# A change to a kernel

A Trainium2 kernel in raw Bass. Each change is traced through the code before it is run; then its result is given, and at the end why.

## The inputs

The reference program's inputs, by name, type and shape:

~~~text
L0_attn_x: float32 [16, 256, 128]
L0_attn_W_theta: float32 [32, 128]
L0_attn_W_phi: float32 [32, 128]
L0_attn_W_g: float32 [128, 128]
L0_ffn_w1_w: float32 [512, 128]
L0_ffn_w1_s: float32 [512]
L0_ffn_w2_w: float32 [512, 128]
L0_ffn_w2_s: float32 [512]
L0_ffn_h1_w: float32 [512, 512]
L0_ffn_h1_s: float32 [512]
L0_ffn_h2_w: float32 [512, 512]
L0_ffn_h2_s: float32 [512]
L0_ffn_w3_w: float32 [128, 512]
L0_ffn_w3_s: float32 [128]
L1_attn_W_Q: float32 [128, 128]
L1_attn_W_K: float32 [128, 128]
L1_attn_W_V: float32 [128, 128]
L1_attn_W_O: float32 [128, 128]
L1_ffn_Wr: float32 [8, 128]
L1_ffn_A: float32 [8, 64, 128]
L1_ffn_Bw: float32 [8, 128, 64]
~~~

## The kernel

This version passes the check below. Parts that the changes do not touch are left out, as marked.

~~~python
from contextlib import ExitStack
from dataclasses import dataclass, field
import numpy as np
import concourse.bass as bass
from concourse import mybir
F32 = mybir.dt.float32
F32R = mybir.dt.float32r
BF16 = mybir.dt.bfloat16
ALU = mybir.AluOpType
ACT = mybir.ActivationFunctionType
AX = mybir.AxisListType.X
NB = 16
S = 256
D = 128
HID = 512
NC = 8
TC = 512
NH = 16
DHEAD = 8
EPS = 1e-5
NEG = -1.0e30
SCALE = float(1.0 / np.sqrt(np.float32(DHEAD)))
PARTS = [(0, 1024), (1024, 3072), (3072, 5632)]
# ... lines 24 to 36 left out
    i: int = 0
    x: int = 0
    emptied: list = field(default_factory=list)
    emptied2: list = field(default_factory=list)
    given: object = None
    src: object = None
    at: dict = field(default_factory=dict)
    done: float = 0.0
TAKES = {
    "weights": [("V", 3.0)], "scan": [("A", 2.0)], "second_parts": [("V", 0.4)], "flag": [("P", 0.1), ("V", 0.1)],
    "mark": [("P", 1.0)], "stat": [("V", 2.1)], "power": [("G", 1.9)], "norm": [("V", 1.0), ("G", 1.8)], "norm_a": [("A", 1.6)],
    "xtf": [("P", 0.5), ("A", 0.6), ("V", 0.7)], "xta": [("P", 0.5), ("A", 0.6)], "xtp": [("P", 0.5), ("A", 0.6)],
    "up": [("P", 0.95)], "silu": [("A", 0.65)], "mul": [("V", 0.75)], "split": [("A", 0.6), ("V", 0.69)],
    "hid": [("P", 0.93)], "gelu": [("A", 0.65)], "down": [("P", 0.93)], "y": [("A", 0.6)],
    "back": [("P", 0.5), ("V", 0.75)], "theta": [("P", 1.0), ("A", 0.6)], "phi": [("P", 0.6), ("A", 0.45)],
    "pg": [("P", 0.5), ("A", 0.35)], "att0": [("P", 1.1), ("V", 0.7)],
    "logit": [("P", 0.6), ("V", 2.3)], "tanh": [("A", 0.25)], "gate": [("V", 0.4)], "scale": [("G", 3.4)],
    "mix": [("P", 2.3), ("V", 0.5)], "expert": [("P", 1.1), ("V", 0.7)], "qk": [("P", 1.0), ("V", 0.7)],
    "turned": [("G", 1.4)], "cast0": [("A", 0.62), ("S", 1.0), ("D", 6.0)], "rest0": [("G", 1.3)],
    "cast1": [("A", 0.62), ("S", 1.0), ("D", 6.0)], "rest1": [("G", 1.3), ("S", 1.0), ("D", 6.0)],
    "reloc": [("S", 2.0), ("D", 6.0)], "value": [("P", 1.0), ("A", 0.6)], "vexp": [("A", 0.4)],
    "ones": [("G", 3.0)],
    "pass1": [("P", 0.5), ("V", 0.95)], "peak": [("V", 0.6)],
    "max_out": [("P", 0.25), ("V", 0.3), ("S", 1.0), ("D", 2.6)],
    "pass2": [("P", 0.32), ("A", 0.7), ("G", 0.65)], "weigh": [("P", 0.95), ("A", 0.38)],
    "ot_out": [("S", 0.5), ("D", 5.0)], "vl_in": [("S", 0.9), ("D", 5.0)], "recip": [("V", 1.75)],
    "norm_out": [("G", 0.75)], "proj": [("P", 0.6), ("V", 0.45)], "store": [("S", 0.5)],
}
KINDS = {"up": "r", "hid": "r", "down": "r", "pass1": "h", "pass2": "h"}
TABLES = {"silu": "silu", "gelu": "gelu", "pass2": "exp"}
WAKE = 0.15
AHEAD = 0.0
KEPT = 4
QUEUED = 1.5
LEAD = 14
QUEUE = [(0, 0), (0, 1), (0, 2)] + [(p, c - 3 * p) for c in range(3, NC) for p in (0, 1)] + [(1, 5), (1, 6), (1, 7)]
class Ring:
    def __init__(self, ids):
        self.ids, self.i = list(ids), -1
        self.free = {k: [] for k in self.ids}
    def get(self, order):
        while True:
            for k in range(len(self.ids)):
                i = self.ids[(self.i + 1 + k) % len(self.ids)]
                free = self.free[i]
                if free is not None and order.left(free) <= order.clock["P"] + AHEAD:
                    self.i = self.ids.index(i)
                    self.free[i] = None
                    return i, free
            yield
class Order:
    def __init__(self):
        self.steps, self.count = [], {}
        self.clock = dict.fromkeys("PVAGS", 0.0)
# ... lines 91 to 93 left out
        self.gr = Ring(range(3))
# ... lines 95 to 108 left out
        self.first = None
        self.turn = {"prep": 0, "reloc": 0, "peaks": 0, "probs": 0}
        self.qfree = [None] * KEPT
        self.vfree = [None] * KEPT
        self.otfree = [[], []]
        self.vcfree = [[], []]
        self.hmfree = []
        self.pbfree = [[], [], [], []]
        self.outs = [0] * NC
        self.scaled = 0
        self.table = self.pe = ""
        self.lay()
    def put(self, name, **k):
        n = self.count.get(name, 0)
        self.count[name] = n + 1
        st = Step(name, n, **k)
        self.steps.append(st)
        src = list(st.src) if isinstance(st.src, (list, tuple)) else [st.src]
        if name in ("hid", "down"):
            src = src[st.x:st.x + 2]
        t = max([s.at["A"] if s.name in ("cast0", "cast1") else s.done for s in src if s is not None] + [self.left(st.emptied), 0.0 if name == "pass2" else self.left(st.emptied2)])
        for eng, us in TAKES[name]:
            if eng == "D":
                t += us
                continue
            if eng == "P":
                kind = KINDS.get(name, "f")
                us += 0.08 * (kind != self.pe)
                self.pe = kind
            if eng == "A" and name in TABLES:
                us += 1.3 * (TABLES[name] != self.table)
                self.table = TABLES[name]
            if eng == "A" and name == "tanh" and self.table == "silu":
                us += 1.3
                self.table = "gelu"
            s0 = max(t, self.clock[eng])
            self.note(eng, s0, s0 + us, name)
            st.at[eng] = self.clock[eng] = s0 + us
            t = st.at[eng] + WAKE
        st.done = t
        return st
    def note(self, eng, a, z, name):
        pass
    def left(self, steps):
        return max([s.at["A"] if s.name == "pass2" else s.at["P"] + 0.5 if s.name == "logit" else s.done
                    for s in steps or []] + [0.0])
    def add(self, prio, job):
        self.jobs.append((prio, len(self.steps), job))
    def run(self):
        while self.jobs:
            n = len(self.steps)
            self.jobs.sort(key=lambda j: (j[0]() if callable(j[0]) else j[0], j[1]))
            for j in list(self.jobs):
                if next(j[2], "end") == "end":
                    self.jobs.remove(j)
                if len(self.steps) > n:
                    break
            else:
                self.clock["P"] += 0.1
    def until(self, t):
        while self.clock["P"] + AHEAD < t:
            yield
    def single(self):
        while True:
            ok = [b for b in range(6) if self.bank[b] is not None and self.left(self.bank[b]) <= self.clock["P"] + AHEAD]
            if ok:
                b = min(ok, key=lambda b: self.left(self.bank[b]))
                free, self.bank[b] = self.bank[b], None
                return b, free
            yield
    def pair(self, eng):
        while True:
            for b in (4, 2, 0):
                if self.clock[eng] < self.clock["P"] + QUEUED and self.bank[b] is not None and self.bank[b + 1] is not None and self.left(self.bank[b] + self.bank[b + 1]) <= self.clock["P"] + AHEAD:
                    return b
            yield
    def layer_norm(self, kind, c, src):
        i, free = yield from self.lnr.get(self)
        st = self.put("stat", kind=kind, c=c, i=i, emptied=free, src=src)
        yield from self.until(st.done - 0.5)
        st = self.put("power", kind=kind, c=c, i=i, x=self.scaled, src=st)
        self.scaled += kind == "n"
        yield from self.until(st.done - 0.5)
        nm = self.put("norm_a" if kind == "n" else "norm", kind=kind, c=c, i=i, src=st)
        yield from self.until(nm.done)
        return i, nm
    def feed(self, s, box):
        p, c = box["ffn"]
        while p and c not in self.l0_done:
            yield
        i, nm = yield from self.layer_norm("f", c, None)
        b, free = yield from self.sr.get(self)
        xt = self.put("xtf", c=c, s=s, i=i, b=b, emptied=free, src=nm)
        self.lnr.free[i] = [xt]
        self.sr.free[b] = [xt]
        box["xt"] = xt
    def next_feed(self, s):
        if not self.queue:
            return None
        box = {"ffn": self.queue.pop(0)}
        self.add(1, self.feed(s, box))
        return box
    def stream(self, s):
        box = self.next_feed(s)
        while box:
            p, c = box["ffn"]
            first = (p, c) == QUEUE[0]
            while "xt" not in box:
                yield
            xt = box["xt"]
            yield from self.until(xt.done)
            parts, last = [], None
            for j in range(4):
                b, free = yield from self.single()
                b2, free2 = yield from self.single()
                mm = self.put("up", c=c, j=j, s=s, b=b, b2=b2, emptied=free, emptied2=free2, src=xt)
                g, gfree = yield from self.gr.get(self)
                si = self.put("silu", c=c, j=j, b=b, i=g, emptied=gfree, src=mm)
                h = self.put("mul", c=c, j=j, b=b2, i=g, src=si)
                self.bank[b], self.bank[b2] = [si], [h]
                if last is not None:
                    parts.append(self.put("split", c=c, j=j - 1, s=s, g=0, i=last.i, src=last))
                    self.gr.free[last.i] = [parts[-1]]
                last = h
                if first and j < 2:
                    self.put("weights", j=1 + j)
# ... lines 235 to 272 left out
    def ending(self, p, c, b, mm):
        _, free = yield from self.yr.get(self)
        y = self.put("y", c=c, b=b, src=mm, emptied=free)
        self.bank[b] = [y]
        yield from self.until(y.done)
        b, free = yield from self.sr.get(self)
        bk = self.put("back", c=c, b=b, emptied=free, src=y)
        self.sr.free[b] = [bk]
        self.yr.free[0] = [bk]
        self.add(2, self.first_moe(c, bk) if p else self.attn0(c, bk))
    def normed_T(self, kind, c, src):
        yield from self.until(src.done - 0.5)
        i, nm = yield from self.layer_norm(kind, c, src)
        x, xfree = yield from self.xtr.get(self)
        b, free = yield from self.sr.get(self)
        xt = self.put("xta", c=c, i=i, x=x, b=b, emptied=free, emptied2=xfree, src=nm)
        self.lnr.free[i] = [xt]
        self.sr.free[b] = [xt]
        yield from self.until(xt.done)
        return x, xt
    def attn0(self, c, src):
# ... lines 294 to 314 left out
        self.l0_done.add(c)
    def moe(self, c, src, kind):
        x, xt = yield from self.normed_T(kind, c, src)
        n, nfree = yield from self.moer.get(self)
# ... lines 319 to 327 left out
        _, gfree = yield from self.gar.get(self)
# ... lines 329 to 337 left out
        self.xtr.free[x] = [o]
        self.moer.free[n] = [o]
        self.sr.free[b] = [o]
        return o
    def first_moe(self, c, src):
        o = yield from self.moe(c, src, "m")
        yield from self.prepare(c, o)
    def prepare(self, c, src):
        sr = self.sr
        yield from self.until(src.done - 0.5)
        i, nm = yield from self.layer_norm("p", c, src)
        x, xfree = yield from self.xpr.get(self)
        b, free = yield from sr.get(self)
        xt = self.put("xtp", c=c, i=i, x=x, b=b, emptied=free, emptied2=xfree, src=nm)
        self.lnr.free[i] = [xt]
        sr.free[b] = [xt]
        yield from self.until(xt.done)
        while self.turn["prep"] != c:
            yield
        yield from self.rope.get(self)
        a = None
        for side in (1, 0):
            for n in range(2):
                if a is not None:
                    yield from self.until(a.at["G"] - 1.0)
                b, free = yield from sr.get(self)
                mm = self.put("qk", c=c, g=side, j=n, x=x, b=b, emptied=free, src=xt)
                sr.free[b] = [mm]
                yield
            a = self.put("turned", c=c, g=side, src=mm)
            for cast, rest in (("cast0", "rest0"), ("cast1", "rest1")):
                yield from self.until(a.done - 0.3)
                a = self.put(cast, c=c, g=side, src=a)
                a = self.put(rest, c=c, g=side, src=a)
        self.rope.free[0] = []
        self.turn["prep"] += 1
        b, free = yield from sr.get(self)
        va = self.put("value", c=c, x=x, b=b, emptied=free)
        sr.free[b] = [va]
        self.xpr.free[x] = [va]
        for h in range(2):
            self.add(6, self.attend(2 * c + h, a, va))
    def opening(self):
        for n in range(KEPT):
            m = 1 if n < 3 else 2
            while len(self.dead) < m:
                yield
            yield from self.until(self.dead[m - 1].done)
            self.qfree[n] = self.vfree[n] = [self.put("ones", i=n, x=m, src=self.dead[m - 1])]
    def attend(self, u, prep, va):
        while self.turn["reloc"] != u or self.qfree[u % KEPT] is None:
            yield
# ... lines 390 to 399 left out
    def lead(self):
        return 5.5 if self.count.get("pass1", 0) < self.count.get("pass2", 0) + LEAD else 6.5
    def peaks(self, u, rl):
        while self.turn["peaks"] != u:
            yield
        yield from self.until(rl.done)
        for i in range(8):
            k = yield from self.pair("V")
            p1 = self.put("pass1", u=u, g=i, src=rl, b=k, emptied=self.bank[k] + self.bank[k + 1])
            self.bank[k] = self.bank[k + 1] = [p1]
            yield
        self.turn["peaks"] += 1
        self.add(3.5, self.maxima(u, p1))
    def maxima(self, u, p1):
        yield from self.until(p1.done - 0.3)
        pk = self.put("peak", u=u, src=p1, emptied=self.hmfree)
        yield from self.until(pk.done)
        b, free = yield from self.sr.get(self)
        mx = self.put("max_out", u=u, b=b, emptied=free, src=pk)
        self.hmfree = [mx]
        self.sr.free[b] = [mx]
        yield from self.until(mx.done)
        self.add(6, self.probs(u, mx))
    def probs(self, u, mx):
# ... lines 424 to 446 left out
        self.add(5, self.fin(u, self.last_weigh))
    def weigh(self, u, g):
        b, free = yield from self.sr.get(self)
        w = self.put("weigh", u=u, g=g, b=b, emptied=free, emptied2=self.otfree[u % 2])
        self.sr.free[b] = [w]
        self.pbfree[2 * g % 4] = self.pbfree[2 * g % 4 + 1] = [w]
        self.last_weigh = w
# ... lines 454 to 464 left out
        on = self.put("norm_out", u=u, src=rc)
# ... lines 466 to 475 left out
    def lay(self):
        self.put("weights", j=0)
        self.add(3, self.stream(0))
        self.add(3, self.stream(1))
        self.add(4, self.opening())
        self.run()
class Once:
    def __init__(self, e, seen=None):
        self.e, self.seen = e, dict(seen or {})
    def wait_ge(self, sem, n):
        if n > 0 and self.seen.get(id(sem), 0) < n:
            self.e.wait_ge(sem, n)
            self.seen[id(sem)] = n
def build(nc, I, out):
    order = Order()
    with ExitStack() as ctx:
        def sb(name, shape, dt=F32):
            return ctx.enter_context(nc.sbuf_tensor(name, shape, dt))
        def sem(name):
            return ctx.enter_context(nc.semaphore(name))
        X = sb("X", [128, 32, D])
        IDN = sb("IDN", [128, 128])
        IDB = sb("IDB", [128, 128], BF16)
        IM = sb("IM", [128, 2, 128], BF16)
        MK = sb("MK", [128, 2, 2, 128], BF16)
        SC = sb("SC", [128, 17])
        TH = sb("TH", [128, 32])
        PG = sb("PG", [128, 160])
        WR = sb("WR", [128, 8])
        AE = sb("AE", [128, 4, 128])
        BT = sb("BT", [128, 4, 128])
        WQ = sb("WQ", [128, 5, 128])
        WO = sb("WO", [128, 128])
        TRI = sb("TRI", [128, 8, 8])
        COS = sb("COS", [128, S])
        SIN = sb("SIN", [128, S])
        MHALF = sb("MHALF", [128, 4])
        ST = sb("ST", [128, 3, 4, 6])
        MV = sb("MV", [128, 3, 4, 2])
        VE = sb("VE", [128, 3, 4])
        RS = sb("RS", [128, 3, 4])
        NR = sb("NR", [128, 3, 4])
        XN = sb("XN", [128, 3, 4, 128])
        XT = sb("XT", [128, 2, TC])
        LG = sb("LG", [128, 2, 2, 8])
        CP = sb("CP", [128, 2, 8, 8])
        CQ = sb("CQ", [128, 2, 8, 8])
        RK = sb("RK", [128, 2, 8])
        SM = sb("SM", [128, 4, 2, 8])
        MXS = sb("MXS", [128, 2])
        GS = sb("GS", [128, 2, 2, 4])
        GA = sb("GA", [128, 8, 128])
        WB = sb("WB", [128, 2, 2, 128])
        FL = sb("FL", [128, 3])
        FS = sb("FS", [128, 4])
        FI = sb("FI", [1, 1], mybir.dt.int32)
        Y = sb("Y", [128, TC])
        THT = sb("THT", [32, TC])
        PH = sb("PH", [128, 4, 160])
        MM = sb("MM", [32, 2, 128])
        XP = sb("XP", [128, 2, TC])
        RA = sb("RA", [128, 2, TC])
        MX = sb("MX", [128, 2, 3, NH])
        HM = sb("HM", [128, 2, 2, NH], BF16)
        MT = sb("MT", [32, 2, S], BF16)
        def staged(stack, name, shape, dt=F32):
            return stack.enter_context(nc.sbuf_tensor(name, shape, dt))
# ... lines 543 to 545 left out
        VS = sb("VS", [128, 32, 128])
        CB = sb("CB", [128, 2, 3, TC], BF16)
        first = ExitStack()
        XH, XL, PH_, PL_ = {}, {}, {}, {}
# ... lines 550 to 555 left out
        G = staged(first, "G", [128, 3, TC])
        WH = staged(first, "WH", [128, 5632], F32R)
        WL = staged(first, "WL", [128, 5632], F32R)
        first.close()
        QS, KS, VA = {}, {}, {}
# ... lines 561 to 564 left out
        PB = sb("PB", [128, 4, 3, 2, 128])
        OT = [sb(f"OT{n}", [128, 4, S]) for n in range(2)]
        VC = sb("VC", [128, 2, S])
        LC = sb("LC", [128, 2, S])
        PSA = ctx.enter_context(nc.psum_tensor("PSA", [128, 8, 512], F32))
        DQ = nc.dram_tensor("dq", [NB, 6, 2, 8, 8, S], BF16)
        DKK = nc.dram_tensor("dk", [NB, 6, 2, 8, 8, S], BF16)
        DO = nc.dram_tensor("do", [NB, 4, 32, 4, S], F32)
# ... lines 573 to 582 left out
        p_logit, p_mix, p_expert, p_xtp, p_qk = (sem(n) for n in ("p_logit", "p_mix", "p_expert", "p_xtp", "p_qk"))
        p_value, p_max, p_pass1, p_pass2, p_weigh = (
            sem(n) for n in ("p_value", "p_max", "p_pass1", "p_pass2", "p_weigh"))
        p_proj, p_flag = sem("p_proj"), sem("p_flag")
        a_xh, a_silu, a_gelu, a_hi, a_y, a_wh = (sem(n) for n in ("a_xh", "a_silu", "a_gelu", "a_hi", "a_y", "a_wh"))
        a_xn, a_xt, a_theta, a_phi, a_pg, a_tanh = (
            sem(n) for n in ("a_xn", "a_xt", "a_theta", "a_phi", "a_pg", "a_tanh"))
        a_xp, a_value, a_vexp, a_prob, a_ot, a_scan, a_cast = (
            sem(n) for n in ("a_xp", "a_value", "a_vexp", "a_prob", "a_ot", "a_scan", "a_cast"))
        v_stat, v_xn, v_xl, v_h, v_lo, v_x = (sem(n) for n in ("v_stat", "v_xn", "v_xl", "v_h", "v_lo", "v_x"))
        v_wh, v_wl, v_sec, v_flag = (sem(n) for n in ("v_wh", "v_wl", "v_sec", "v_flag"))
        v_lg, v_rank, v_gs, v_wb = (sem(n) for n in ("v_lg", "v_rank", "v_gs", "v_wb"))
        v_turn, v_mx, v_peak, v_mt, v_rc = (sem(n) for n in ("v_turn", "v_mx", "v_peak", "v_mt", "v_rc"))
        g_c, g_rs, g_nr, g_xn, g_ones, g_ga, g_turn, g_rest, g_sel, g_on = (
            sem(n) for n in ("g_c", "g_rs", "g_nr", "g_xn", "g_ones", "g_ga", "g_turn", "g_rest", "g_sel", "g_on"))
        xin = I["x"].rearrange("b (c p) d -> p (b c) d", p=128)
        xout = out.rearrange("b (c p) d -> p (b c) d", p=128)
        n_w4 = 11 * 16
        n_dk = 6 * 16
        def bank(i):
            return PSA[:, i, :]
        def chunk(c):
            return X[:, 4 * c:4 * c + 4, :].rearrange("p a d -> p (a d)")
        def cut(t, k):
            return t[:, TC * k:TC * k + TC]
        nth_down, k = {}, 0
        for st in order.steps:
# ... lines 610 to 613 left out
        for st in order.steps:
# ... lines 615 to 618 left out
        def emptied(w, steps):
            for st in steps:
                m = st.n + 1
                if st.name == "xtf":
                    w.wait_ge(v_xl, m)
                elif st.name == "xta":
                    w.wait_ge(a_xt, m)
# ... lines 626 to 629 left out
                elif st.name == "mul":
                    w.wait_ge(v_h, m)
                elif st.name == "split":
                    w.wait_ge(v_lo, m)
                elif st.name == "y":
                    w.wait_ge(a_y, m)
                elif st.name in ("back", "att0", "expert", "proj"):
                    w.wait_ge(v_x, nth_x[id(st)])
                elif st.name == "flag":
                    w.wait_ge(v_flag, m)
# ... lines 640 to 663 left out
        def wh_done(w, part):
            if part == 0:
                w.wait_ge(v_wh, 1)
            else:
                w.wait_ge(a_wh, part)
        def ffns_dead(w, n):
            for st in order.dead[:n]:
                w.wait_ge(p_down, nth_down[id(st)])
        def tensor(e, w, steps, lo):
            def term(o, col, hi, low, part, first, last):
                e.matmul(o, WH[:, col:col + 128], hi, start=first, stop=False)
                if lo:
                    w.wait_ge(v_wl, part + 1)
                    e.matmul(o, WL[:, col:col + 128], hi, start=False, stop=False)
                return e.matmul(o, WH[:, col:col + 128], low, start=False, stop=last)
            for st in steps:
                n, c, b, u, g = st.n, st.c, st.b, st.u, st.g
                if st.name in ("xtf", "xta", "xtp"):
                    if st.src.name == "norm_a":
                        w.wait_ge(a_xn, st.src.n + 1)
                    else:
                        w.wait_ge(v_xn, st.src.n + 1)
                        w.wait_ge(g_xn, st.src.n + 1)
                    w.wait_ge(s_w[0], 32)
                    emptied(w, st.emptied)
                    for j in range(4):
                        t = e.transpose(PSA[:, b, 128 * j:128 * j + 128], XN[:, st.i, j, :], IDN[:, :])
                    t.then_inc({"xtf": p_xtf, "xta": p_xta, "xtp": p_xtp}[st.name], 1)
                elif st.name == "up":
                    j = st.j
# ... lines 694 to 699 left out
                elif st.name == "hid":
                    H, L = PH_[st.s, "ab"[g]], PL_[st.s, "ab"[g]]
# ... lines 702 to 709 left out
                elif st.name == "down":
                    H, L = PH_[st.s, "a"], PL_[st.s, "a"]
# ... lines 712 to 792 left out
                elif st.name == "pass1":
                    K, Q = KS[u % KEPT], QS[u % KEPT]
                    w.wait_ge(s_qs[u % KEPT], 64 * (u // KEPT + 1))
                    w.wait_ge(g_c, 4)
                    emptied(w, st.emptied)
                    for k in range(2):
# ... lines 799 to 809 left out
                elif st.name == "max_out":
                    w.wait_ge(v_peak, 3 * st.src.n + 3)
                    emptied(w, st.emptied)
                    T = PSA[0:32, b, 0:128].bitcast(BF16)
# ... lines 814 to 817 left out
                elif st.name == "pass2":
                    K, Q = KS[u % KEPT], QS[u % KEPT]
# ... lines 820 to 829 left out
                elif st.name == "weigh":
                    V = VA[u % KEPT]
                    w.wait_ge(g_sel, 8 * u + 2 * g + 2)
                    w.wait_ge(a_vexp, u + 1)
                    emptied(w, st.emptied)
                    for k in range(2):
                        for v in range(4):
                            P = PB[:, (2 * g + v // 2) % 4, :, v % 2, :]
# ... lines 838 to 840 left out
                elif st.name == "proj":
                    w.wait_ge(g_on, st.src.n + 1)
                    emptied(w, st.emptied)
                    for k in range(2):
# ... lines 845 to 847 left out
        def vector(e, w):
            for st in order.steps:
                n, c, b, i, u, g = st.n, st.c, st.b, st.i, st.u, st.g
                if st.name == "stat":
                    w.wait_ge(s_x[c], 16)
                    w.wait_ge(v_x, ages[id(st)])
                    for s in st.emptied:
                        w.wait_ge({"xtf": p_xtf, "xta": p_xta, "xtp": p_xtp}[s.name], s.n + 1)
                    for j in range(4):
                        t = e.bn_stats(ST[:, i, j, :], X[:, 4 * c + j, :])
                    t.then_inc(v_stat, 1)
                    w.wait_ge(v_stat, 3 * n + 1)
                    for j in range(4):
                        t = e.bn_aggr(MV[:, i, j, :], ST[:, i, j, :])
                    t.then_inc(v_stat, 1)
                    w.wait_ge(v_stat, 3 * n + 2)
                    e.tensor_scalar(VE[:, i, :], MV[:, i, :, 1], EPS, None, ALU.add).then_inc(v_stat, 1)
                elif st.name == "norm":
                    w.wait_ge(g_rs, st.src.n + 1)
                    for j in range(2, 4):
                        t = e.tensor_scalar(XN[:, i, j, :], X[:, 4 * c + j, :], MV[:, i, j, 0:1], RS[:, i, j:j + 1],
                                            ALU.subtract, ALU.mult)
                    t.then_inc(v_xn, 1)
                elif st.name == "xtf":
                    w.wait_ge(a_xh, n + 1)
                    e.tensor_tensor(XL[st.s][:, :], bank(b), XH[st.s][:, :], ALU.subtract).then_inc(v_xl, 1)
                elif st.name == "mul":
                    w.wait_ge(p_up, 2 * n + 2)
                    w.wait_ge(a_silu, n + 1)
                    w.wait_ge(s_w[0], 32)
                    e.scalar_tensor_tensor(out=G[:, i, :], in0=bank(b), scalar=SC[:, 4 + st.j:5 + st.j],
                                           in1=G[:, i, :], op0=ALU.mult, op1=ALU.mult).then_inc(v_h, 1)
                elif st.name == "split":
                    dst, h = "aba"[g], (G[:, i, :] if g == 0 else bank(b))
                    w.wait_ge(a_hi, n + 1)
                    e.tensor_tensor(cut(PL_[st.s, dst], st.j), h, cut(PH_[st.s, dst], st.j),
                                    ALU.subtract).then_inc(v_lo, 1)
                elif st.name == "back":
                    w.wait_ge(p_back, n + 1)
                    w.wait_ge(v_x, ages[id(st)])
                    e.scalar_tensor_tensor(out=chunk(c), in0=bank(b), scalar=0.5, in1=chunk(c), op0=ALU.mult,
                                           op1=ALU.add).then_inc(v_x, 1)
                elif st.name in ("att0", "expert"):
                    w.wait_ge({"att0": p_att0, "expert": p_expert}[st.name], n + 1)
                    w.wait_ge(v_x, ages[id(st)])
                    e.tensor_tensor(chunk(c), bank(b), chunk(c), ALU.add).then_inc(v_x, 1)
                elif st.name == "proj":
                    w.wait_ge(p_proj, n + 1)
                    w.wait_ge(v_x, ages[id(st)])
                    half = X[:, 2 * u:2 * u + 2, :].rearrange("p a d -> p (a d)")
                    e.tensor_tensor(half, PSA[:, b, 0:256], half, ALU.add).then_inc(v_x, 1)
                elif st.name == "weights":
                    a, z = PARTS[st.j]
# ... lines 901 to 913 left out
                elif st.name == "logit":
                    L = LG[:, i, :, :]
# ... lines 916 to 927 left out
                    before = TRI[:, :, :].rearrange("p (o i) j -> p o i j", o=1).to_broadcast([128, 2, 8, 8])
                    e.tensor_tensor(CQ[:, :, :, :], CQ[:, :, :, :], before, ALU.mult).then_inc(v_rank, 1)
                    w.wait_ge(v_rank, 8 * n + 2)
                    e.tensor_tensor(CP[:, :, :, :], CP[:, :, :, :], CQ[:, :, :, :], ALU.add).then_inc(v_rank, 1)
                    w.wait_ge(v_rank, 8 * n + 3)
                    e.tensor_reduce(RK[:, :, :], CP[:, :, :, :], AX, ALU.add).then_inc(v_rank, 1)
                    w.wait_ge(v_rank, 8 * n + 4)
                    e.tensor_scalar(SM[:, 2, :, :], RK[:, :, :], 2.0, 0.25, ALU.is_lt, ALU.mult).then_inc(v_rank, 1)
                    w.wait_ge(v_rank, 8 * n + 5)
                    e.scalar_tensor_tensor(out=SM[:, 0, :, :], in0=L, scalar=2.0, in1=SM[:, 2, :, :], op0=ALU.mult,
                                           op1=ALU.mult).then_inc(v_rank, 1)
                    w.wait_ge(v_rank, 8 * n + 6)
                    e.tensor_reduce(MXS[:, :], SM[:, 0, :, :], AX, ALU.add).then_inc(v_rank, 1)
                    w.wait_ge(v_rank, 8 * n + 7)
                    e.tensor_tensor(SM[:, 3, :, :], L,
                                    MXS[:, :].rearrange("p (h o) -> p h o", o=1).to_broadcast([128, 2, 8]),
                                    ALU.subtract).then_inc(v_rank, 1)
                elif st.name == "gate":
                    w.wait_ge(a_tanh, st.src.n + 1)
                    for p in range(2):
                        R = slice(64 * p, 64 * p + 64)
                        e.scalar_tensor_tensor(
                            out=GS[R, i, :, :], in0=SM[R, 1, :, :].rearrange("p h (c t) -> p h c t", t=2)[:, :, :, p],
                            scalar=1.0, in1=SM[R, 2, :, :].rearrange("p h (c t) -> p h c t", t=2)[:, :, :, p],
                            op0=ALU.add, op1=ALU.mult).then_inc(v_gs, 1)
                elif st.name == "mix":
                    w.wait_ge(p_mix, n + 1)
# ... lines 955 to 959 left out
                elif st.name == "qk":
                    w.wait_ge(p_qk, n + 1)
                    w.wait_ge(s_w[4], n_w4)
                    w.wait_ge(g_rest, 2 * (n // 2))
                    T = (COS, SIN)[st.j][:, :].rearrange("p (o s) -> p o s", o=1).to_broadcast([128, 2, S])
                    e.tensor_tensor(RA[:, st.j, :].rearrange("p (h s) -> p h s", h=2),
                                    bank(b).rearrange("p (h s) -> p h s", h=2), T, ALU.mult).then_inc(v_turn, 1)
                elif st.name == "pass1":
                    w.wait_ge(p_pass1, n + 1)
# ... lines 969 to 971 left out
                elif st.name == "peak":
                    M = MX[:, u % 2, :, :]
# ... lines 974 to 977 left out
                    w.wait_ge(v_peak, 3 * n + 1)
                    e.tensor_scalar(HM[:, :, 0, :], M[:, 0:2, :], -1.0, None, ALU.mult).then_inc(v_peak, 1)
                    w.wait_ge(v_peak, 3 * n + 2)
                    e.scalar_tensor_tensor(out=HM[:, :, 1, :], in0=M[:, 0:2, :], scalar=-1.0, in1=HM[:, :, 0, :],
                                           op0=ALU.mult, op1=ALU.subtract).then_inc(v_peak, 1)
                elif st.name == "max_out":
                    w.wait_ge(p_max, n + 1)
                    if u >= 2:
                        w.wait_ge(s_m[(u - 2) % KEPT], 32 * ((u - 2) // KEPT + 1))
                    e.tensor_copy(MT[:, u % 2, :], PSA[0:32, b, 0:128].bitcast(BF16)).then_inc(v_mt, 1)
                elif st.name == "recip":
                    w.wait_ge(s_vl[u % 2], 32 * (u // 2 + 1))
                    e.reciprocal(LC[:, u % 2, :], LC[:, u % 2, :]).then_inc(v_rc, 1)
        def scalar(e, w):
            for st in order.steps:
                n, c, b, i, u, g = st.n, st.c, st.b, st.i, st.u, st.g
                if st.name == "norm_a":
                    w.wait_ge(g_nr, 2 * n + 2)
                    for j in range(4):
                        t = e.activation(XN[:, i, j, :], X[:, 4 * c + j, :], ACT.Identity, bias=NR[:, i, j:j + 1],
                                         scale=RS[:, i, j:j + 1])
                    t.then_inc(a_xn, 1)
                elif st.name == "xtf":
                    w.wait_ge(p_xtf, n + 1)
                    e.activation(XH[st.s][:, :], bank(b), ACT.Copy).then_inc(a_xh, 1)
                elif st.name == "silu":
                    w.wait_ge(p_up, 2 * n + 1)
                    w.wait_ge(s_w[0], 32)
                    for s in st.emptied:
                        w.wait_ge(v_lo, s.n + 1)
                    e.activation(G[:, i, :], bank(b), ACT.Silu, scale=SC[:, st.j:st.j + 1]).then_inc(a_silu, 1)
                elif st.name == "gelu":
                    w.wait_ge(p_hid, n + 1)
                    k = 8 + 4 * g + st.j
                    e.activation(bank(b), bank(b), ACT.Gelu, scale=SC[:, k:k + 1]).then_inc(a_gelu, 1)
                elif st.name == "split":
                    dst = "aba"[g]
                    if g == 0:
                        w.wait_ge(v_h, st.src.n + 1)
                    else:
                        w.wait_ge(a_gelu, st.src.n + 1)
                    e.activation(cut(PH_[st.s, dst], st.j), G[:, i, :] if g == 0 else bank(b), ACT.Copy).then_inc(a_hi, 1)
                elif st.name == "y":
                    w.wait_ge(p_down, nth_down[id(st.src)])
                    w.wait_ge(p_back, n)
                    e.activation(Y[:, :], bank(b), ACT.Copy, scale=SC[:, 16:17]).then_inc(a_y, 1)
                elif st.name == "weights" and st.j:
                    a, z = PARTS[st.j]
# ... lines 1026 to 1032 left out
                elif st.name == "xta":
                    w.wait_ge(p_xta, n + 1)
                    for s in st.emptied2:
                        w.wait_ge({"phi": p_phi, "expert": p_expert}[s.name], s.n + 1)
                    e.activation(XT[:, st.x, :], bank(b), ACT.Copy).then_inc(a_xt, 1)
                elif st.name == "theta":
# ... lines 1039 to 1046 left out
                elif st.name == "pg":
                    w.wait_ge(p_pg, n + 1)
                    e.activation(MM[:, :, :].rearrange("p a d -> p (a d)"), PSA[0:32, b, 0:256], ACT.Copy,
                                 scale=float(1.0 / np.sqrt(128.0))).then_inc(a_pg, 1)
                elif st.name == "tanh":
                    w.wait_ge(v_rank, 8 * st.src.n + 8)
# ... lines 1053 to 1058 left out
                elif st.name in ("cast0", "cast1"):
                    k = 2 * n + (1 if st.name == "cast0" else 2)
                    if st.name == "cast0":
                        w.wait_ge(g_turn, n + 1)
                        w.wait_ge(s_dk[(c - 1) % 2][g], n_dk * ((c + 1) // 2))
                    else:
                        w.wait_ge(g_rest, 2 * n + 1)
                    e.activation(CB[:, g, k - 2 * n - 1, :], RA[:, 0, :], ACT.Copy).then_inc(a_cast, 1)
                elif st.name == "value":
# ... lines 1068 to 1071 left out
                elif st.name == "vexp":
                    w.wait_ge(a_value, st.src.n + 1)
                    w.wait_ge(g_ones, min(u, KEPT - 1) + 1)
                    for s in st.emptied:
                        if s.name == "weigh":
# ... lines 1077 to 1080 left out
                elif st.name == "pass2":
# ... lines 1082 to 1085 left out
                    e.activation(PB[:, n % 4, :, :, :].rearrange("p t l q -> p l t q"),
                                 PSA[:, b:b + 2, 0:384].rearrange("p l (t q) -> p l t q", t=3), ACT.Exp,
                                 scale=SCALE).then_inc(a_prob, 1)
                elif st.name == "weigh":
                    w.wait_ge(p_weigh, n + 1)
# ... lines 1091 to 1094 left out
        def gpsimd(e, w):
            e.memset(FS[:, 3:4], 1.0).then_inc(g_c, 1)
            e.memset(MHALF[:, :], -0.5).then_inc(g_c, 1)
            for st in order.steps:
                n, c, i, u, g = st.n, st.c, st.i, st.u, st.g
                if st.name == "power":
                    w.wait_ge(g_c, 2)
                    w.wait_ge(v_stat, 3 * st.src.n + 3)
                    e.tensor_tensor(RS[:, i, :], VE[:, i, :], MHALF[:, :], ALU.pow).then_inc(g_rs, 1)
                    if st.kind == "n":
                        w.wait_ge(g_rs, n + 1)
                        e.tensor_tensor(NR[:, i, :], MV[:, i, :, 0], RS[:, i, :], ALU.mult).then_inc(g_nr, 1)
                        w.wait_ge(g_nr, 2 * st.x + 1)
                        e.tensor_scalar(NR[:, i, :], NR[:, i, :], -1.0, 1.0, ALU.mult, ALU.mult).then_inc(g_nr, 1)
                elif st.name == "norm":
                    w.wait_ge(g_rs, st.src.n + 1)
                    for j in range(2):
                        t = e.tensor_scalar(XN[:, i, j, :], X[:, 4 * c + j, :], MV[:, i, j, 0:1], RS[:, i, j:j + 1],
                                            ALU.subtract, ALU.mult)
                    t.then_inc(g_xn, 1)
                elif st.name == "mark":
                    w.wait_ge(s_w[0], 32)
                    e.tensor_copy(IDB[:, :], IDN[:, :])
                    w.wait_ge(s_w[4], n_w4)
                    e.tensor_copy(IM[:, :, :].rearrange("p a q -> p (a q)"),
                                  GA[:, 0:2, :].rearrange("p a q -> p (a q)")).then_inc(g_c, 1)
                    for k in range(2):
                        t = e.tensor_copy(MK[:, :, k, :], GA[:, 2:4, :])
                    t.then_inc(g_c, 1)
                elif st.name == "ones":
                    ffns_dead(w, st.x)
                    e.memset(KS[i][:, :, :], 1.0)
                    e.memset(VA[i][:, :, :, :], 1.0).then_inc(g_ones, 1)
                elif st.name == "scale":
                    w.wait_ge(v_gs, 2 * n + 2)
                    w.wait_ge(g_c, 4)
                    for s in st.emptied:
                        w.wait_ge(p_mix, s.n + 1)
                    for h in range(2):
                        for k in range(4):
                            e.tensor_scalar(GA[:, 4 * h + k, :], AE[:, k, :], GS[:, i, h, k:k + 1], 1.0, ALU.mult,
                                            ALU.mult).then_inc(g_ga, 1)
                elif st.name == "turned":
                    w.wait_ge(v_turn, 2 * n + 2)
                    e.tensor_tensor(RA[:, 0, :], RA[:, 0, :], RA[:, 1, :], ALU.add).then_inc(g_turn, 1)
                elif st.name == "rest0":
                    w.wait_ge(a_cast, 2 * n + 1)
                    e.tensor_tensor(RA[:, 0, :], RA[:, 0, :], CB[:, g, 0, :], ALU.subtract).then_inc(g_rest, 1)
                elif st.name == "rest1":
                    w.wait_ge(a_cast, 2 * n + 2)
                    e.tensor_tensor(CB[:, g, 2, :], RA[:, 0, :], CB[:, g, 1, :], ALU.subtract).then_inc(g_rest, 1)
                elif st.name == "pass2":
                    P = PB[:, n % 4, 0:2, :, :].rearrange("p t l q -> p (t l) q")
                    w.wait_ge(a_prob, n + 1)
                    e.affine_select(out=P, in_=P, compare_op=ALU.is_ge, fill=0.0, base=0,
                                    pattern=[[0, 4], [1, 128]], channel_multiplier=-1).then_inc(g_sel, 1)
                elif st.name == "norm_out":
                    w.wait_ge(v_rc, st.src.n + 1)
                    e.tensor_tensor(VC[:, u % 2, :], VC[:, u % 2, :], LC[:, u % 2, :], ALU.mult).then_inc(g_on, 1)
        def sync(e, w):
            e.dma_start(X[:, 0:4, :], xin[:, 0:4, :]).then_inc(s_x[0], 16)
# ... lines 1156 to 1170 left out
            def spread(st, part):
                for h in range(2):
                    to = (DQ, DKK)[st.g][2 * st.c + h, places[st.g][part]].rearrange("t l w g s -> (l w g) t s")
                    m = to.shape[1]
                    e.dma_start(to, CB[:, st.g, part, S * h:S * h + S].rearrange("p (o s) -> p o s", o=1).to_broadcast(
                        [128, m, S])).then_inc(s_dk[st.c % 2][st.g], 16)
            for st in order.steps:
# ... lines 1178 to 1184 left out
                elif st.name == "rest1":
                    w.wait_ge(g_rest, 2 * n + 2)
                    spread(st, 2)
                elif st.name == "reloc":
                    for side in range(2):
                        w.wait_ge(s_dk[c % 2][side], n_dk * (c // 2 + 1))
                    w.wait_ge(g_ones, min(u, KEPT - 1) + 1)
                    for s in st.emptied:
                        if s.name == "pass2":
# ... lines 1194 to 1218 left out
        split = next(i for i, st in enumerate(order.steps) if st.name == "mark")
        @block.sync
        def _(e):
            sync(e, Once(e))
        @block.tensor
        def _(e):
            w = Once(e)
            tensor(e, w, order.steps[:split], True)
            w.wait_ge(v_flag, 1)
            some = e.value_load(FI[0:1, 0:1], min_val=0, max_val=128)
            with e.If(some > 0):
                tensor(e, Once(e, w.seen), order.steps[split:], True)
            with e.Else():
                tensor(e, Once(e, w.seen), order.steps[split:], False)
        @block.vector
        def _(e):
            vector(e, Once(e))
        @block.scalar
        def _(e):
            scalar(e, Once(e))
        @block.gpsimd
        def _(e):
            gpsimd(e, Once(e))
def kernel(**inputs):
# ... lines 1243 to 1245 left out
    T = lambda a: np.ascontiguousarray(a.T)
    def rows(a):
        return np.ascontiguousarray(a.reshape(-1, 128, a.shape[1]).transpose(1, 0, 2).reshape(128, -1))
# ... lines 1249 to 1277 left out
    I = {k: nc.dram_tensor(f"in_{k}", v.shape, mybir.dt.from_np(v.dtype), kind="ExternalInput").ap()
         for k, v in arrays.items()}
    out = nc.dram_tensor("out_0", (NB, S, D), F32, kind="ExternalOutput").ap()
# ... lines 1281 to 1284 left out
~~~

## The check

Each version is built for the chip and then run in the instruction-level simulator with its race detector on. The run must end, and the outputs must be finite and agree with the reference within bounds. A version can fail by a data race, a semaphore race, a deadlock, NaN or inf, wrong values, a read of memory that it has not written, or a refusal by the build. The simulator fills memory that was never written with NaN and refuses most reads of bytes that still belong to an earlier tile.

## Change 1, to the kernel above

~~~diff
--- before.py
+++ after.py
@@ -43,24 +43,23 @@
     at: dict = field(default_factory=dict)
     done: float = 0.0
 TAKES = {
-    "weights": [("V", 3.0)], "scan": [("A", 2.0)], "second_parts": [("V", 0.4)], "flag": [("P", 0.1), ("V", 0.1)],
-    "mark": [("P", 1.0)], "stat": [("V", 2.1)], "power": [("G", 1.9)], "norm": [("V", 1.0), ("G", 1.8)], "norm_a": [("A", 1.6)],
-    "xtf": [("P", 0.5), ("A", 0.6), ("V", 0.7)], "xta": [("P", 0.5), ("A", 0.6)], "xtp": [("P", 0.5), ("A", 0.6)],
-    "up": [("P", 0.95)], "silu": [("A", 0.65)], "mul": [("V", 0.75)], "split": [("A", 0.6), ("V", 0.69)],
-    "hid": [("P", 0.93)], "gelu": [("A", 0.65)], "down": [("P", 0.93)], "y": [("A", 0.6)],
-    "back": [("P", 0.5), ("V", 0.75)], "theta": [("P", 1.0), ("A", 0.6)], "phi": [("P", 0.6), ("A", 0.45)],
-    "pg": [("P", 0.5), ("A", 0.35)], "att0": [("P", 1.1), ("V", 0.7)],
-    "logit": [("P", 0.6), ("V", 2.3)], "tanh": [("A", 0.25)], "gate": [("V", 0.4)], "scale": [("G", 3.4)],
-    "mix": [("P", 2.3), ("V", 0.5)], "expert": [("P", 1.1), ("V", 0.7)], "qk": [("P", 1.0), ("V", 0.7)],
-    "turned": [("G", 1.4)], "cast0": [("A", 0.62), ("S", 1.0), ("D", 6.0)], "rest0": [("G", 1.3)],
-    "cast1": [("A", 0.62), ("S", 1.0), ("D", 6.0)], "rest1": [("G", 1.3), ("S", 1.0), ("D", 6.0)],
-    "reloc": [("S", 2.0), ("D", 6.0)], "value": [("P", 1.0), ("A", 0.6)], "vexp": [("A", 0.4)],
-    "ones": [("G", 3.0)],
-    "pass1": [("P", 0.5), ("V", 0.95)], "peak": [("V", 0.6)],
-    "max_out": [("P", 0.25), ("V", 0.3), ("S", 1.0), ("D", 2.6)],
-    "pass2": [("P", 0.32), ("A", 0.7), ("G", 0.65)], "weigh": [("P", 0.95), ("A", 0.38)],
-    "ot_out": [("S", 0.5), ("D", 5.0)], "vl_in": [("S", 0.9), ("D", 5.0)], "recip": [("V", 1.75)],
-    "norm_out": [("G", 0.75)], "proj": [("P", 0.6), ("V", 0.45)], "store": [("S", 0.5)],
+    "weights": [("V", 3.0)], "scan": [("A", 2.0)], "second_parts": [("V", 0.6)], "flag": [("P", 0.1), ("V", 0.1)],
+    "mark": [("P", 1.0)], "stat": [("V", 1.35)], "power": [("G", 1.15)], "scaled": [("V", 0.1)], "norm": [("V", 0.52), ("G", 1.56)], "norm_a": [("A", 1.55)],
+    "xtf": [("P", 0.5), ("A", 0.5), ("V", 0.6)], "xta": [("P", 0.5), ("A", 0.5)], "xtp": [("P", 0.5), ("A", 0.5)],
+    "up": [("P", 0.97)], "silu": [("A", 0.57)], "mul": [("V", 0.66)], "split": [("A", 0.51), ("V", 0.6)],
+    "hid": [("P", 0.96)], "gelu": [("A", 0.69)], "down": [("P", 0.96)], "y": [("A", 0.57)],
+    "back": [("P", 0.45), ("V", 0.6)], "theta": [("P", 0.98), ("A", 0.48)], "phi": [("P", 0.51), ("A", 0.35)],
+    "pg": [("P", 1.0), ("A", 0.3)], "att0": [("P", 1.07), ("V", 0.6)],
+    "logit": [("P", 0.6), ("V", 2.2)], "tanh": [("A", 0.12)], "gate": [("V", 0.4)], "scale": [("G", 2.8)],
+    "mix": [("P", 2.2), ("V", 0.4)], "expert": [("P", 1.05), ("V", 0.6)], "qk": [("P", 0.95), ("V", 0.6)],
+    "turned": [("G", 1.25)], "cast0": [("A", 0.53), ("S", 1.0), ("D", 4.0)], "rest0": [("G", 1.15)],
+    "cast1": [("A", 0.53), ("S", 1.0), ("D", 4.0)], "rest1": [("G", 1.15), ("S", 1.0), ("D", 4.0)],
+    "reloc": [("S", 2.0), ("D", 6.0)], "value": [("P", 1.1), ("A", 0.52)], "vexp": [("A", 0.31)],
+    "ones": [("G", 2.7)], "pass1": [("P", 0.52), ("V", 0.86)], "peak": [("V", 0.6)],
+    "max_out": [("P", 0.22), ("V", 0.2), ("S", 1.0), ("D", 2.6)],
+    "pass2": [("P", 0.28), ("A", 0.69), ("G", 0.6)], "weigh": [("P", 0.88), ("A", 0.28)],
+    "ot_out": [("S", 0.5), ("D", 6.0)], "vl_in": [("S", 0.9), ("D", 4.0)], "recip": [("V", 1.67)],
+    "norm_out": [("G", 0.7)], "proj": [("P", 0.72), ("V", 0.34)], "store": [("S", 0.5)],
 }
 KINDS = {"up": "r", "hid": "r", "down": "r", "pass1": "h", "pass2": "h"}
 TABLES = {"silu": "silu", "gelu": "gelu", "pass2": "exp"}
@@ -115,7 +114,6 @@
         self.hmfree = []
         self.pbfree = [[], [], [], []]
         self.outs = [0] * NC
-        self.scaled = 0
         self.table = self.pe = ""
         self.lay()
     def put(self, name, **k):
@@ -165,6 +163,7 @@
                     break
             else:
                 self.clock["P"] += 0.1
+                assert self.clock["P"] < 1e4, "no job can go on"
     def until(self, t):
         while self.clock["P"] + AHEAD < t:
             yield
@@ -186,9 +185,10 @@
         i, free = yield from self.lnr.get(self)
         st = self.put("stat", kind=kind, c=c, i=i, emptied=free, src=src)
         yield from self.until(st.done - 0.5)
-        st = self.put("power", kind=kind, c=c, i=i, x=self.scaled, src=st)
-        self.scaled += kind == "n"
-        yield from self.until(st.done - 0.5)
+        st = self.put("power", kind=kind, c=c, i=i, src=st)
+        yield from self.until(st.done - 0.3)
+        if kind == "n":
+            st = self.put("scaled", c=c, i=i, src=st)
         nm = self.put("norm_a" if kind == "n" else "norm", kind=kind, c=c, i=i, src=st)
         yield from self.until(nm.done)
         return i, nm
@@ -344,6 +344,8 @@
         yield from self.prepare(c, o)
     def prepare(self, c, src):
         sr = self.sr
+        while self.turn["prep"] != c:
+            yield
         yield from self.until(src.done - 0.5)
         i, nm = yield from self.layer_norm("p", c, src)
         x, xfree = yield from self.xpr.get(self)
@@ -352,8 +354,6 @@
         self.lnr.free[i] = [xt]
         sr.free[b] = [xt]
         yield from self.until(xt.done)
-        while self.turn["prep"] != c:
-            yield
         yield from self.rope.get(self)
         a = None
         for side in (1, 0):
@@ -365,12 +365,12 @@
                 sr.free[b] = [mm]
                 yield
             a = self.put("turned", c=c, g=side, src=mm)
+            self.turn["prep"] += side == 0
             for cast, rest in (("cast0", "rest0"), ("cast1", "rest1")):
                 yield from self.until(a.done - 0.3)
                 a = self.put(cast, c=c, g=side, src=a)
                 a = self.put(rest, c=c, g=side, src=a)
         self.rope.free[0] = []
-        self.turn["prep"] += 1
         b, free = yield from sr.get(self)
         va = self.put("value", c=c, x=x, b=b, emptied=free)
         sr.free[b] = [va]
@@ -589,12 +589,13 @@
             sem(n) for n in ("a_xn", "a_xt", "a_theta", "a_phi", "a_pg", "a_tanh"))
         a_xp, a_value, a_vexp, a_prob, a_ot, a_scan, a_cast = (
             sem(n) for n in ("a_xp", "a_value", "a_vexp", "a_prob", "a_ot", "a_scan", "a_cast"))
-        v_stat, v_xn, v_xl, v_h, v_lo, v_x = (sem(n) for n in ("v_stat", "v_xn", "v_xl", "v_h", "v_lo", "v_x"))
+        v_stat, v_nr, v_xn, v_xl, v_h, v_lo, v_x = (
+            sem(n) for n in ("v_stat", "v_nr", "v_xn", "v_xl", "v_h", "v_lo", "v_x"))
         v_wh, v_wl, v_sec, v_flag = (sem(n) for n in ("v_wh", "v_wl", "v_sec", "v_flag"))
         v_lg, v_rank, v_gs, v_wb = (sem(n) for n in ("v_lg", "v_rank", "v_gs", "v_wb"))
         v_turn, v_mx, v_peak, v_mt, v_rc = (sem(n) for n in ("v_turn", "v_mx", "v_peak", "v_mt", "v_rc"))
-        g_c, g_rs, g_nr, g_xn, g_ones, g_ga, g_turn, g_rest, g_sel, g_on = (
-            sem(n) for n in ("g_c", "g_rs", "g_nr", "g_xn", "g_ones", "g_ga", "g_turn", "g_rest", "g_sel", "g_on"))
+        g_c, g_rs, g_xn, g_ones, g_ga, g_turn, g_rest, g_sel, g_on = (
+            sem(n) for n in ("g_c", "g_rs", "g_xn", "g_ones", "g_ga", "g_turn", "g_rest", "g_sel", "g_on"))
         xin = I["x"].rearrange("b (c p) d -> p (b c) d", p=128)
         xout = out.rearrange("b (c p) d -> p (b c) d", p=128)
         n_w4 = 11 * 16
@@ -860,8 +861,10 @@
                     for j in range(4):
                         t = e.bn_aggr(MV[:, i, j, :], ST[:, i, j, :])
                     t.then_inc(v_stat, 1)
-                    w.wait_ge(v_stat, 3 * n + 2)
-                    e.tensor_scalar(VE[:, i, :], MV[:, i, :, 1], EPS, None, ALU.add).then_inc(v_stat, 1)
+                elif st.name == "scaled":
+                    w.wait_ge(g_rs, st.src.n + 1)
+                    e.scalar_tensor_tensor(out=NR[:, i, :], in0=MV[:, i, :, 0], scalar=-1.0, in1=RS[:, i, :],
+                                           op0=ALU.mult, op1=ALU.mult).then_inc(v_nr, 1)
                 elif st.name == "norm":
                     w.wait_ge(g_rs, st.src.n + 1)
                     for j in range(2, 4):
@@ -992,7 +995,7 @@
             for st in order.steps:
                 n, c, b, i, u, g = st.n, st.c, st.b, st.i, st.u, st.g
                 if st.name == "norm_a":
-                    w.wait_ge(g_nr, 2 * n + 2)
+                    w.wait_ge(v_nr, st.src.n + 1)
                     for j in range(4):
                         t = e.activation(XN[:, i, j, :], X[:, 4 * c + j, :], ACT.Identity, bias=NR[:, i, j:j + 1],
                                          scale=RS[:, i, j:j + 1])
@@ -1101,11 +1104,6 @@
                     w.wait_ge(g_c, 2)
                     w.wait_ge(v_stat, 3 * st.src.n + 3)
                     e.tensor_tensor(RS[:, i, :], VE[:, i, :], MHALF[:, :], ALU.pow).then_inc(g_rs, 1)
-                    if st.kind == "n":
-                        w.wait_ge(g_rs, n + 1)
-                        e.tensor_tensor(NR[:, i, :], MV[:, i, :, 0], RS[:, i, :], ALU.mult).then_inc(g_nr, 1)
-                        w.wait_ge(g_nr, 2 * st.x + 1)
-                        e.tensor_scalar(NR[:, i, :], NR[:, i, :], -1.0, 1.0, ALU.mult, ALU.mult).then_inc(g_nr, 1)
                 elif st.name == "norm":
                     w.wait_ge(g_rs, st.src.n + 1)
                     for j in range(2):
~~~

### Trace

1. Hunks in order.
- `TAKES`: new durations, and a new `"scaled": [("V", 0.1)]`. These feed only the order model.
- `__init__`: `self.scaled` goes.
- `run`: an assertion that the model clock stays below 1e4.
- `layer_norm`: `power` loses `x`, and a `scaled` step on V follows it for kind "n".
- `prepare`: the turn wait moves ahead of the layer norm. The turn increment moves to just after `turned` of side 0.
- Semaphores: `v_nr` is added and `g_nr` is dropped.
- vector `stat`: the wait `3 * n + 2` and the `VE` write with its `then_inc(v_stat, 1)` go.
- vector `scaled`: writes `NR` from `MV` and `RS`.
- scalar `norm_a`: waits on `v_nr`.
- gpsimd `power`: the two `NR` instructions go.

2. `TAKES` and the assertion. A model duration adds no device wait. Every name passed to `put` must be a key of `TAKES`, and the new name "scaled" is one. The old table's names all reappear: weights, scan, second_parts, flag, mark, ones, store and the rest. A reordering changes buffer turns, but `emptied` lists come from the same rings. Nothing closes wrongly here.

3. `scaled` and `NR`. Does Vector read `RS` after GpSimd has written it? `w.wait_ge(g_rs, st.src.n + 1)` uses `st.src`, the power step, and power n increments `g_rs` once, so the count is n+1. `MV` was written by Vector in `stat`. That write carries a `v_stat` increment, and power is meant to wait on it before `g_rs`. The operands are [128,4] fp32 in SBUF, with a scalar of -1.0 and two SBUF tensors starting at partition 0. That is legal, and the quadrants are equal.

4. `norm_a`. `st.src` is now the scaled step, because `st` was reassigned. Scaled n gives one `v_nr`, so `w.wait_ge(v_nr, st.src.n + 1)` counts correctly. The wait also covers `RS`, since scaled itself waited on `g_rs`. In `tensor`, `st.src.name == "norm_a"` still picks `a_xn`. No printed `g_nr` remains. This part closes.

5. `prepare`. Can two chunks now share `RA`? The increment moves earlier, but `yield from self.rope.get(self)` still waits for `self.rope.free[0] = []`, set after the last `rest1`. The device also has `w.wait_ge(g_rest, 2 * (n // 2))` before `qk` writes `RA`. For c=0, side 0 gives qk n=2 and 3, so the wait is 2, met by rest0 and rest1 of side 1. For c=1 the first qk is n=4, with a wait of 4. The count holds. The chunk order is kept because chunk c+1 can pass only after chunk c has both `turned` steps.

6. vector `stat`, the count. Each stat now increments `v_stat` twice: after `bn_stats` and after `bn_aggr`. The remaining wait is still `w.wait_ge(v_stat, 3 * n + 1)`. Does it come out for n=0? Before it the count is 1 and the wait is for 1, so it passes. After `bn_aggr` the count is 2.

7. The second stat. In what order does Vector meet it? `lay` puts weights 0, then streams 0 and 1. Each stream pops a queue entry, (0,0) and (0,1), and adds a feed of priority 1. Both have p=0, so neither waits on `l0_done`. Feed 0 puts stat 0 and yields in `until`. Feed 1 then puts stat 1 before any norm. The `lnr` constructor is left out, but `ST` and `MV` have three slots. Even if stat 1 came later, its count would be the same.

Stat 1: the count before it is 2, and `bn_stats` makes it 3. The wait is `3 * 1 + 1` = 4. The only instruction that could raise `v_stat` is the `bn_aggr` behind this wait, in Vector's own stream. Could a left-out Vector line raise it? The passing code had exactly three increments per stat against waits 3n+1, 3n+2 and 3n+3. An extra unseen increment would make those waits loose, and the names in the left-out branches have their own semaphores. So Vector stops at stat 1 for ever.

8. gpsimd `power`. It still has `w.wait_ge(v_stat, 3 * st.src.n + 3)` and reads `VE[:, i, :]`. Who writes `VE` now? The only printed writer was the removed `tensor_scalar`. Power 0 waits for 3, which stat 1's `bn_stats` supplies. So it goes on and reads `VE[:, 0, :]`, never written and therefore NaN in the simulator, and `RS[:, 0, :]` becomes NaN. Power 1 waits for 6, and the count stays at 3.

9. What follows if the simulator does not stop on that operand? Vector never reaches norm 0, so `v_xn` stays at 0. `tensor` waits for `v_xn` ≥ 1 in the first `xtf`, PE never transposes, and Scalar waits on `p_xtf`. Had norm 0 come before stat 1 in Vector's stream, power 0 would never see 3 and Vector would hang on `g_rs`. The hang holds for either order, while the NaN read depends on the order in step 7.

10. A middle trip confirms the gap. Stat 10 would reach 21 after `bn_stats` and wait for 31. The shortfall only grows, and no later trip can repair it.

11. Weighing. The new `scaled` path and the `prepare` move are sound. The removed `VE` instruction took with it the third increment that Vector's own `3 * n + 1` and GpSimd's `3 * st.src.n + 3` count on. That makes a hang certain on every order. The unwritten `VE` reaches power 0 shortly before it and could be reported as NaN or as an unwritten read instead. The forecast is a run that cannot end, with Vector stuck in its second `stat`.

Verdict before the run: it deadlocks (chance of passing: 2 in 100).

### Result

The version read memory that it had not written, or went out of bounds.

~~~text
RuntimeError: Attempt to read data for sbuf tensor VE (id: 25) accessed memory that's uninitialized
~~~

## Trying a fix

Step 8 found this fault: the uninitialized SBUF tensor `VE` in the message is the operand of `power`, whose only printed writer the change removed. Steps 6 and 7 hold the lost third `v_stat` increment. Restoring that write with its wait cures both; weakening the counts would not.

~~~diff
--- before.py
+++ after.py
@@ -862,4 +862,6 @@
                         t = e.bn_aggr(MV[:, i, j, :], ST[:, i, j, :])
                     t.then_inc(v_stat, 1)
+                    w.wait_ge(v_stat, 3 * n + 2)
+                    e.tensor_scalar(VE[:, i, :], MV[:, i, :, 1], EPS, None, ALU.add).then_inc(v_stat, 1)
                 elif st.name == "scaled":
                     w.wait_ge(g_rs, st.src.n + 1)
~~~

Each stat again gives three increments, so the waits for 3n+1, 3n+2 and 3n+3 are all met, and `power` reads a written `VE`. Vector's wait for 3n+2 also orders `MV` before `scaled` reads it. `NR` stays on Vector, and the earlier turn in `prepare` stays. The remaining risk is that this new order of steps meets a left-out count or buffer rule that the early stop hid. Chance of passing: 87 in 100.

The patched version failed with a data race.

~~~text
PsumBankConflict: PSUM bank conflict (core 0): Activation READ(PSA) and the earlier PE WRITE(PSA) both use PSUM bank 3, partitions 0-31, and nothing orders them: the earlier instruction is PE instruction #366 and engine Activation is only synchronized with PE instructions through #362. Two engines may not access one 2048-byte PSUM bank within the same 32-partition quadrant at the same time, reads included and whether or not their bytes overlap (here partitions 0-127 on PE and 0-127 on Activation): the bank is one single-ported RAM per partition and the hardware does not arbitrate. On trn2 the NEFF runs to completion and NRT reports TRAINIUM_NC_ERROR_TYPE_PSUM_COLLISION (NRT_EXEC_COMPLETED_WITH_ERR, code 1004), a colliding read can return corrupted data and a colliding Activation or DVE write is mostly dropped; measured for every pairing of a PE write, an Activation read or write and a DVE read or write in one block, clean across quadrants and across banks. Order the two with a semaphore wait, or put them on different banks. (neuron-cc's scheduler fences such pairs, in a pass concours
~~~

### A second try, on top of the first

The first fault is gone; another that it hid now shows, in a message cut after "in a pass concours". In `stream`, `up` is put before `gr.get`, which may yield, and `silu` after it. Two streams can thus put their silus in the other order than their ups. `silu` nevertheless waits for `p_up` at `2 * n + 1`, its own number. Likely Activation waited for the other stream's first half, PE #362, and #366 writes the bank 3 that Activation reads. The new `TAKES` durations likely brought that order. The waits must take the number from `src`; `mul` needs it too. `scale` likely carries the same slip across `gar.get`, so it takes the number of the gate that last filled its `GS` slot.

~~~diff
--- before.py
+++ after.py
@@ -878,5 +878,5 @@
                     e.tensor_tensor(XL[st.s][:, :], bank(b), XH[st.s][:, :], ALU.subtract).then_inc(v_xl, 1)
                 elif st.name == "mul":
-                    w.wait_ge(p_up, 2 * n + 2)
+                    w.wait_ge(p_up, 2 * st.src.src.n + 2)
                     w.wait_ge(a_silu, n + 1)
                     w.wait_ge(s_w[0], 32)
@@ -1007,5 +1007,5 @@
                     e.activation(XH[st.s][:, :], bank(b), ACT.Copy).then_inc(a_xh, 1)
                 elif st.name == "silu":
-                    w.wait_ge(p_up, 2 * n + 1)
+                    w.wait_ge(p_up, 2 * st.src.n + 1)
                     w.wait_ge(s_w[0], 32)
                     for s in st.emptied:
@@ -1099,4 +1099,5 @@
                     e.activation(OT[u % 2][:, g, :], PSA[:, b, 0:256], ACT.Copy).then_inc(a_ot, 1)
         def gpsimd(e, w):
+            gates = {}
             e.memset(FS[:, 3:4], 1.0).then_inc(g_c, 1)
             e.memset(MHALF[:, :], -0.5).then_inc(g_c, 1)
@@ -1126,6 +1127,8 @@
                     e.memset(KS[i][:, :, :], 1.0)
                     e.memset(VA[i][:, :, :, :], 1.0).then_inc(g_ones, 1)
+                elif st.name == "gate":
+                    gates[i] = n
                 elif st.name == "scale":
-                    w.wait_ge(v_gs, 2 * n + 2)
+                    w.wait_ge(v_gs, 2 * gates[i] + 2)
                     w.wait_ge(g_c, 4)
                     for s in st.emptied:
~~~

Each `silu` and `mul` now waits for its own up, whichever stream's turn comes first; where the orders agree, the counts are unchanged. PE needs neither step to finish that up, so the higher count should not close a cycle. The gate number follows the `GS` slot that both steps name. The main risk is that bank 3 was read by `gelu`, whose `p_hid` count rests on left-out lines, or that another count depends on the new order. Chance of passing: 69 in 100.

The patched version passed the check.

The pass bears out the `p_up` pairing, though the patched version was not run on a chip. The two tries together cure both faults. They take back the removal of the `VE` write and its wait, and they keep the rest of the change. The `scale` edit was not tested alone and rests on left-out lines, as does the reading of #362 and #366, since the matmuls of `up` are not printed. `gelu` still waits for `p_hid` by its own number; whether its order can differ is not shown.

## Why change 1 failed

A wait by count releases on whichever increments reach that count, so the increments and the waits must pair. The printed code decides the first fault; for the second, the printed waits and the pass agree.

For `VE`, the third `v_stat` increment protected the read before the change: it came from the write itself, so `3 * st.src.n + 3` covered the data. Without it, `bn_stats` of stat 1 supplies the count of 3 that power 0 waits for.

For bank 3, `silu` numbered itself although `gr.get` can yield after `up`. Before the change nothing but the order that the model laid protected it: the nth `silu` followed the nth `up`. With another order, the count stands for the other stream's `up`. The Trainium skill's PSUM page forbids two engines in one bank and quadrant at once.

A chip would be harmed by both: without the increment Vector never leaves stat 1, and `RS` would come from leftover bytes; with the wrong pairing the engines can collide in PSUM.

The trace in hindsight. Step 11 went wrong. It ranked the hang first as certain "on every order", although it also wrote that the unwritten `VE` reaches power 0 "shortly before it".

Step 8 already held the answer, but it let NaN flow into `RS`, whereas the check refuses this read of unwritten memory by `power` at once. A stalled engine is reported only when nothing else can move, and power 0 still could. So on the order that step 7 chose, the refused read comes before any deadlock report.

The other order, norm 0 ahead of stat 1, would hang with no `VE` read. Step 7 preferred stat 1 first from `layer_norm`, whose `until(st.done - 0.5)` lets the other feed put its stat. The message agrees.

The counts in steps 6, 7 and 10 hold on recount.

Step 2 closed the new durations too quickly with "Nothing closes wrongly here". A model duration adds no device wait, but it can change the order of steps that a wait by number silently assumes. The first try exposed that second fault, and the patched version passed once `silu` and `mul` took the number of their own `up`. Step 11 likewise called only the `scaled` path and the `prepare` move sound and did not return to the durations. The edits in `layer_norm` and `prepare` can reorder the model's steps as well, and which edit brought the other order was not tried alone.

To carry over. When a diff deletes an instruction that both writes a buffer and raises a semaphore, replay the waiters with the lower count: a later increment can release a reader of the unwritten buffer before the engines stall. Rank that read ahead of the hang when the reader can still move. When a diff changes a model that orders the steps, check each wait that counts by its own number across a yield.
